# A change to a kernel

A Trainium2 kernel in raw Bass. Each change is traced through the code before it is run; then its result is given, and at the end why.

## The inputs

The reference program's inputs, by name, type and shape:

~~~text
x: float32 [64, 128, 128]
ctx_1024: float32 [64, 120, 128]
L0_xattn_Wq: float32 [128, 128]
L0_xattn_bq: float32 [128]
L0_xattn_Wk: float32 [128, 128]
L0_xattn_bk: float32 [128]
L0_xattn_Wv: float32 [128, 128]
L0_xattn_bv: float32 [128]
L0_ffn_router_w: float32 [8, 128]
L0_ffn_actor_w1: float32 [50, 128]
L0_ffn_actor_b1: float32 [50]
L0_ffn_actor_w2: float32 [6, 50]
L0_ffn_actor_b2: float32 [6]
L0_ffn_gate_w: float32 [8, 336, 128]
L0_ffn_up_w: float32 [8, 336, 128]
L0_ffn_down_w: float32 [8, 128, 336]
~~~

## The kernel

This version passes the check below. Parts that the changes do not touch are left out, as marked.

~~~python
from contextlib import ExitStack
import numpy as np
import concourse.bass as bass
from concourse import mybir
F32 = mybir.dt.float32
F16 = mybir.dt.float16
U32 = mybir.dt.uint32
ALU = mybir.AluOpType
ACT = mybir.ActivationFunctionType
AX = mybir.AxisListType
P = 128
BATCHES, CTX = 64, 120
BB = 4
NT = BB * P
NC = BB * CTX
BLOCKS = BATCHES // BB
EXPERTS, HIDDEN = 8, 336
ROWS = P // EXPERTS
TILES = HIDDEN // ROWS
ACTOR, KMAX = 50, 6
EPS = 1e-5
GELU_C, GELU_A = 0.7978845608028654, 0.044715
SCALE = float(P) ** -0.5
G_BANKS, U_BANKS = 2, 3
RING, HRING = 3, 6
DOWN_LAG = 4
PAIR = 2 * TILES
W_TOP = 256.0
H_SCALE = 2.0 ** -7
S_SCALE = 256.0
ROUTE_STEPS = 16
def program(nc, x, ctx_t, wcols, pcols, bv, b2, w2t, gate_t, up_t, down_t, ident, ident16, sel, tri, iota, out):
# ... lines 33 to 35 left out
    with ExitStack() as stack:
        def sb(name, shape, dt=F32):
            return stack.enter_context(nc.sbuf_tensor(name, shape, dt))
        def sem(name):
            return stack.enter_context(nc.semaphore(name))
        bank = [stack.enter_context(nc.psum_tensor(f"bank{k}", [P, 512], F32)) for k in range(8)]
        wcol_sb = sb("wcol_sb", [P, 3 * P + EXPERTS + ACTOR])
        wq_t, wk_t, wv_t = (wcol_sb[:, k * P:(k + 1) * P] for k in range(3))
        router_t = wcol_sb[:, 3 * P:3 * P + EXPERTS]
        w1_t = wcol_sb[:, 3 * P + EXPERTS:]
        pcol_sb = sb("pcol_sb", [P, 3])
# ... lines 47 to 50 left out
        ident_sb = sb("ident_sb", [P, P])
# ... lines 52 to 55 left out
        eps_sb = sb("eps_sb", [P, BB])
        neg_half = sb("neg_half", [P, BB])
        work = sb("work", [P, 2 * TILES * P])
        raw = [work[:, 0:TILES * P], work[:, TILES * P:], sb("raw_down", [P, TILES * P])[:]]
        w_hi = [sb(f"{n}_hi", [P, TILES * P], F16) for n in ("gate", "up", "down")]
        w_lo = [sb(f"{n}_lo", [P, TILES * P], F16) for n in ("gate", "up", "down")]
        w_abs = sb("w_abs", [P, 3])
        w_top = sb("w_top", [P, 3])
        w_pow = sb("w_pow", [P, 3])
        w_inv = sb("w_inv", [P, 3])
        w_mul = sb("w_mul", [P, 3])
        silu_scale = sb("silu_scale", [P, 1])
        h_scale = sb("h_scale", [P, 1])
        y_scale = sb("y_scale", [P, 2])
        x2_all = sb("x2_all", [P, BLOCKS, BB, P])
        xn_hi = sb("xn_hi", [P, BLOCKS, NT], F16)
        xn_lo = sb("xn_lo", [P, BLOCKS, NT], F16)
        route_exp = sb("route_exp", [P, BLOCKS, BB, EXPERTS])
        actor_log = sb("actor_log", [P, BLOCKS, BB, KMAX])
        x_in = [sb(f"x_in{k}", [P, BB, P]) for k in range(2)]
        ctx_in = [sb(f"ctx_in{k}", [P, NC]) for k in range(2)]
        stats1 = sb("stats1", [P, BB, 6])
        mv1 = [sb(f"mv1_{k}", [P, BB, 2]) for k in range(2)]
        ve1 = sb("ve1", [P, BB])
        rstd1 = sb("rstd1", [P, BB])
        xn_nat = [sb(f"xn_nat{k}", [P, BB, P]) for k in range(2)]
        xb = [sb(f"xb{k}", [P, BB, P]) for k in range(2)]
# ... lines 83 to 86 left out
        neg_max = [sb(f"neg_max{k}", [P, BB]) for k in range(2)]
        probs = sb("probs", [P, BB, CTX])
        sums = [sb(f"sums{k}", [P, BB]) for k in range(2)]
        inv_sum = sb("inv_sum", [P, BB])
        probs_t = sb("probs_t", [CTX, BB * P])
        stats2 = sb("stats2", [P, BB, 6])
        mv2 = [sb(f"mv2_{k}", [P, BB, 2]) for k in range(2)]
        ve2 = sb("ve2", [P, BB])
        rstd2 = [sb(f"rstd2_{k}", [P, BB]) for k in range(2)]
        xn2_nat = sb("xn2_nat", [P, BB, P])
        xn2_t = sb("xn2_t", [P, NT])
        route_max = sb("route_max", [P, BB])
        a_sb = sb("a_sb", [ACTOR, NT])
        shared = [sb(f"shared{k}", [P, NT]) for k in range(5)]
        a_sq, a_poly, a_arg, a_tanh, a_gelu2 = (buf[0:ACTOR, :] for buf in shared)
        al_raw = sb("al_raw", [P, BB, KMAX])
# ... lines 103 to 126 left out
        weights_in = [sem(f"weights_in{k}") for k in range(3)]
# ... lines 128 to 131 left out
        w_stat = sem("w_stat")
        w_all = sem("w_all")
        w_chain = sem("w_chain")
        w_hi_done = sem("w_hi_done")
        w_split = sem("w_split")
        ln1_stats, ln1_mv, ln1_ve, ln1_rstd, xn_ready, xb_ready = (
            sem(n) for n in ("ln1_stats", "ln1_mv", "ln1_ve", "ln1_rstd", "xn_ready", "xb_ready"))
        t1_done, xnt_ready, kp_done, kt_ready, vp_done, v_ready, qp_done, qt_ready = (
            sem(n) for n in ("t1_done", "xnt_ready", "kp_done", "kt_ready", "vp_done", "v_ready", "qp_done",
                             "qt_ready"))
        e_done, max_ready, exp_done, pt_done, ptt_ready, o_done, inv_ready, x2_ready = (
            sem(n) for n in ("e_done", "max_ready", "exp_done", "pt_done", "ptt_ready", "o_done", "inv_ready",
                             "x2_ready"))
        ln2_stats, ln2_mv, ln2_ve, ln2_rstd, xn2_ready, t2_done, xn2t_ready, hi_ready, lo_ready = (
            sem(n) for n in ("ln2_stats", "ln2_mv", "ln2_ve", "ln2_rstd", "xn2_ready", "t2_done", "xn2t_ready",
                             "hi_ready", "lo_ready"))
        ah_done, a_ready, sq_ready, poly_ready, arg_ready, tanh_ready, gelu_ready, al_done, al_add, al_ready = (
            sem(n) for n in ("ah_done", "a_ready", "sq_ready", "poly_ready", "arg_ready", "tanh_ready",
                             "gelu_ready", "al_done", "al_add", "al_ready"))
        r_done, rmax_ready, rsub_ready, rexp_ready = (
            sem(n) for n in ("r_done", "rmax_ready", "rsub_ready", "rexp_ready"))
# ... lines 153 to 159 left out
        N_CONSTS = 11
        def wait(eng, s, value):
            if not isinstance(value, int) or value > 0:
                eng.wait_ge(s, value)
        def live(slot, lag):
            return not isinstance(slot, int) or 0 <= slot - lag < BLOCKS
        def slots(eng, body):
            for s in range(-1, 4):
                body(s, s % 2)
            with eng.Fori(2, BLOCKS // 2 - 1) as i:
                body(2 * i, 0)
                body(2 * i + 1, 1)
            for s in range(BLOCKS - 2, BLOCKS + 3):
                body(s, s % 2)
        block = stack.enter_context(nc.Block())
        @block.sync
        def _(sp):
            for dst, src in ((wcol_sb[:], wcols), (pcol_sb[:], pcols), (ident_sb[:], ident),
                             (bv_sb[:], bv.partition_broadcast(P)), (b2_sb[:], b2.partition_broadcast(P)),
                             (w2_sb[:], w2t), (ident16_sb[:], ident16), (sel_sb[:], sel),
                             (tri_sb[:], tri), (iota_sb[:], iota)):
                sp.dma_start(dst, src).then_inc(consts_in, 16)
            def loads(b, par, n):
                wait(sp, xb_ready, b - 1)
                sp.dma_start(x_in[par][:], x_blocks[b]).then_inc(x_loaded[par], 16)
                wait(sp, vp_done, b - 1)
                sp.dma_start(ctx_in[par][:], ctx_blocks[b]).then_inc(ctx_loaded[par], 16)
            loads(0, 0, 0)
            loads(1, 1, 0)
            for k, w in enumerate((gate_t, up_t, down_t)):
                sp.dma_start(raw[k], w).then_inc(weights_in[k], 16)
            with sp.Fori(1, BLOCKS // 2) as i:
                loads(2 * i, 0, i)
                loads(2 * i + 1, 1, i)
            with sp.Fori(0, BLOCKS // 2) as i:
                for par in range(2):
                    sp.wait_ge(out_ready, 2 * i + par + 1)
                    sp.dma_start(out_blocks[2 * i + par], out_sb[par]).then_inc(stored[par], 16)
            for par in range(2):
                sp.wait_ge(stored[par], 16 * (BLOCKS // 2))
        @block.tensor
        def _(pe):
            mm = nc.tensor.matmul
            def slot(s, par):
                if live(s, 0):
                    pe.wait_ge(xn_ready, s + 1)
                    wait(pe, xn2t_ready, s - 3 + 1)
                    for b in range(BB):
                        last = nc.tensor.transpose(bank[0][:, b * P:(b + 1) * P], xn_nat[par][:, b, :], ident_sb[:])
                    last.then_inc(t1_done, 1)
                if live(s, 1):
                    pe.wait_ge(qt_ready, s)
                    wait(pe, exp_done, BB * (s - 1))
                    for b in range(BB):
                        last = mm(bank[4][:, b * CTX:(b + 1) * CTX], q_t[:, b * P:(b + 1) * P],
                                  k_t[:, b * CTX:(b + 1) * CTX], start=True, stop=True)
                    last.then_inc(e_done, 1)
                if live(s, 0):
                    pe.wait_ge(ctx_loaded[par], 8 * (s - par) + 16)
                    wait(pe, kt_ready, s)
                    wait(pe, rsub_ready, s - 3 + 1)
                    mm(bank[1][:, 0:NC], wk_t, ctx_in[par][:], start=True, stop=True).then_inc(kp_done, 1)
                    wait(pe, v_ready, s)
                    for b in range(BB):
                        last = mm(bank[2][0:CTX, b * P:(b + 1) * P], ctx_in[par][:, b * CTX:(b + 1) * CTX], wv_t,
                                  start=True, stop=True)
                    last.then_inc(vp_done, 1)
                    pe.wait_ge(xnt_ready, s + 1)
                    wait(pe, qt_ready, s)
                    mm(bank[3][:], wq_t, xn_t[:], start=True, stop=True).then_inc(qp_done, 1)
                if live(s, 1):
                    pe.wait_ge(exp_done, BB * s)
                    wait(pe, ptt_ready, s - 1)
                    for b in range(BB):
                        last = nc.tensor.transpose(bank[5][0:CTX, b * P:(b + 1) * P], probs[:, b, :], ident_sb[:])
                    last.then_inc(pt_done, 1)
                if live(s, 2):
                    pe.wait_ge(xn2_ready, s - 1)
                    wait(pe, xnt_ready, s + 1 if not isinstance(s, int) else min(s + 1, BLOCKS))
                    for b in range(BB):
                        last = nc.tensor.transpose(bank[0][:, b * P:(b + 1) * P], xn2_nat[:, b, :], ident_sb[:])
                    last.then_inc(t2_done, 1)
                if live(s, 1):
                    pe.wait_ge(ptt_ready, s)
                    pe.wait_ge(v_ready, s)
# ... lines 245 to 247 left out
                                  v_sb[1 - par][:, b * P:(b + 1) * P], start=True, stop=True)
                    last.then_inc(o_done, 1)
                if live(s, 3):
                    pe.wait_ge(gelu_ready, s - 3 + 1)
                    for b in range(BB):
                        last = mm(bank[7][:, b * KMAX:(b + 1) * KMAX], a_gelu2[:, b * P:(b + 1) * P], w2_sb[:],
                                  start=True, stop=True)
                    last.then_inc(al_done, 1)
                if live(s, 2):
                    pe.wait_ge(xn2t_ready, s - 1)
                    wait(pe, al_add, s - 2)
                    mm(bank[7][0:ACTOR, :], w1_t, xn2_t[:], start=True, stop=True).then_inc(ah_done, 1)
                    wait(pe, kt_ready, s + 1 if not isinstance(s, int) else min(s + 1, BLOCKS))
                    for b in range(BB):
                        last = mm(bank[1][:, NC + b * EXPERTS:NC + (b + 1) * EXPERTS], xn2_t[:, b * P:(b + 1) * P],
                                  router_t, start=True, stop=True)
                    last.then_inc(r_done, 1)
            pe.wait_ge(consts_in, 16 * (N_CONSTS - 1))
            slots(pe, slot)
            def score_transposes(t):
                pe.wait_ge(route_step, ROUTE_STEPS * (t + 1))
                wait(pe, out_ready, t - 2)
                for b in range(BB):
                    last = nc.tensor.transpose(bank[7][0:2 * EXPERTS, :].bitcast(F16)[:, b * P:(b + 1) * P],
                                               score16[:, b, :], ident16_sb[:])
                last.then_inc(st_done, 1)
            def score_broadcast(t):
                pe.wait_ge(st_ready, t + 1)
                mm(bank[7][:], sel_sb[:], score_t[:], start=True, stop=True).then_inc(bc_done, 1)
            def result_transposes(t):
                pe.wait_ge(y_ready, t + 1)
                wait(pe, bc_ready, t + 3 if not isinstance(t, int) else min(t + 3, BLOCKS))
                for b in range(BB):
                    last = nc.tensor.transpose(bank[7][:, b * P:(b + 1) * P], y_sb[:, b * P:(b + 1) * P], ident_sb[:])
                last.then_inc(yt_done, 1)
            def split_product(dst, w, tile, hi, lo, start, stop):
                cols = slice(tile * P, (tile + 1) * P)
                mm(dst, w_hi[w][:, cols], lo, start=start, stop=False)
                mm(dst, w_lo[w][:, cols], hi, start=False, stop=False)
                return mm(dst, w_hi[w][:, cols], hi, start=False, stop=stop)
# ... lines 288 to 311 left out
                        score_broadcast(t + 1)
                    if j == 18 and not (first and par == 0):
                        result_transposes(t - 1)
            pe.wait_ge(w_split, 3)
            pe.wait_ge(lo_ready, BLOCKS)
            pe.wait_ge(hi_ready, BLOCKS)
            pe.wait_ge(al_ready, BLOCKS)
            pe.wait_ge(rsub_ready, BLOCKS)
            pe.wait_ge(x2_ready, BLOCKS)
            score_transposes(0)
# ... lines 322 to 331 left out
        def _(act):
            af = nc.scalar.activation
            def slot(s, par):
                if live(s, 1):
                    pe_prev = 1 - par
                    act.wait_ge(max_ready, s)
                    wait(act, pt_done, s - 1)
                    wait(act, inv_ready, s - 2)
                    for b in range(BB):
                        af(probs[:, b, :], bank[4][:, b * CTX:(b + 1) * CTX], ACT.Exp, bias=neg_max[pe_prev][:, b:b + 1],
                           accum_out=sums[pe_prev][:, b:b + 1]).then_inc(exp_done, 1)
                if live(s, 0):
                    act.wait_ge(t1_done, s + 1)
                    wait(act, qp_done, s)
                    af(xn_t[:], bank[0][:], ACT.Copy).then_inc(xnt_ready, 1)
                    act.wait_ge(kp_done, s + 1)
                    wait(act, e_done, s)
                    af(k_t[:], bank[1][:, 0:NC], ACT.Identity, bias=pcol_sb[:, 1:2]).then_inc(kt_ready, 1)
                    act.wait_ge(qp_done, s + 1)
                    af(q_t[:], bank[3][:], ACT.Identity, bias=bq_scaled[:], scale=SCALE).then_inc(qt_ready, 1)
                if live(s, 3):
                    act.wait_ge(arg_ready, s - 2)
                    wait(act, gelu_ready, s - 3)
                    af(a_tanh, a_arg, ACT.Tanh, scale=GELU_C).then_inc(tanh_ready, 1)
                if live(s, 1):
                    act.wait_ge(pt_done, s)
                    wait(act, o_done, s - 1)
                    af(probs_t[:], bank[5][0:CTX, :], ACT.Copy).then_inc(ptt_ready, 1)
                if live(s, 2):
                    act.wait_ge(t2_done, s - 1)
                    wait(act, r_done, s - 2)
                    wait(act, hi_ready, s - 2)
                    wait(act, lo_ready, s - 2)
                    af(xn2_t[:], bank[0][:], ACT.Copy).then_inc(xn2t_ready, 1)
                    act.wait_ge(ah_done, s - 1)
                    wait(act, gelu_ready, s - 2)
                    af(a_sb[:], bank[7][0:ACTOR, :], ACT.Identity, bias=pcol_sb[0:ACTOR, 2:3]).then_inc(a_ready, 1)
                    act.wait_ge(a_ready, s - 1)
                    wait(act, poly_ready, s - 2)
                    af(a_sq, a_sb[:], ACT.Square, scale=GELU_A ** 0.5).then_inc(sq_ready, 1)
            act.wait_ge(consts_in, 16 * (N_CONSTS - 1))
            act.wait_ge(setup_vec, 2)
            nc.scalar.preload_act_table(ACT.Exp)
            slots(act, slot)
            act.wait_ge(rsub_ready, BLOCKS)
            af(route_exp[:], route_exp[:], ACT.Exp).then_inc(rexp_ready, 1)
            act.wait_ge(w_chain, 4)
            def score_copy(t):
                act.wait_ge(st_done, t + 1)
                wait(act, bc_done, t)
                af(score_t[:], bank[7][0:2 * EXPERTS, :].bitcast(F16)[:, 0:NT], ACT.Copy).then_inc(st_ready, 1)
            def score_spread(t, par):
                act.wait_ge(bc_done, t + 1)
                wait(act, weighted_ready, TILES * (t - 1))
                af(score_bc[par], bank[7][:], ACT.Copy, scale=1.0 / S_SCALE).then_inc(bc_ready, 1)
            def result_copy(t, par):
                act.wait_ge(down_done, TILES * (t + 1))
                wait(act, yt_done, t)
                af(y_sb, bank[5 + par][:], ACT.Copy, scale=y_scale[:, 1:2]).then_inc(y_ready, 1)
            def high_part(i, p):
                tile = PAIR * i + p
                act.wait_ge(hid_ready, tile + 1)
                wait(act, down_done, tile - HRING + 1)
                af(hid_hi[p % HRING][:], hid[p % RING], ACT.Copy).then_inc(hid_hi_ready, 1)
            def pair(i, first):
                for p in range(PAIR):
# ... lines 398 to 422 left out
        def _(pool):
            g = nc.gpsimd
            g.memset(eps_sb[:], EPS).then_inc(setup_pool, 1)
            g.memset(neg_half[:], -0.5).then_inc(setup_pool, 1)
            pool.wait_ge(setup_pool, 2)
            pool.wait_ge(consts_in, 16 * (N_CONSTS - 1))
            def slot(s, par):
                nxt = 1 - par
                if live(s, -1):
                    pool.wait_ge(ln1_mv, s + 2)
                    wait(pool, xn_ready, s + 1)
                    g.tensor_tensor(ve1[:], mv1[nxt][:, :, 1], eps_sb[:], ALU.add).then_inc(ln1_ve, 1)
                    pool.wait_ge(ln1_ve, s + 2)
                    g.tensor_tensor(rstd1[:], ve1[:], neg_half[:], ALU.pow).then_inc(ln1_rstd, 1)
                    pool.wait_ge(ln1_rstd, s + 2)
                    wait(pool, t1_done, s)
                if live(s, 3):
                    pool.wait_ge(sq_ready, s - 2)
                    wait(pool, arg_ready, s - 3)
                    g.tensor_tensor(a_poly, a_sq, a_sb[:], ALU.mult).then_inc(poly_ready, 1)
                if live(s, -1):
                    for b in range(BB):
                        last = g.tensor_scalar(xn_nat[nxt][:, b, :], x_in[nxt][:, b, :], mv1[nxt][:, b, 0:1],
                                               rstd1[:, b:b + 1], ALU.subtract, ALU.mult)
                    last.then_inc(xn_ready, 1)
                if live(s, 3):
                    pool.wait_ge(poly_ready, s - 2)
                    wait(pool, tanh_ready, s - 3)
                    g.tensor_tensor(a_arg, a_poly, a_sb[:], ALU.add).then_inc(arg_ready, 1)
                if live(s, -1):
                    wait(pool, x2_ready, s)
                    g.tensor_tensor(xb[nxt][:], x_in[nxt][:], bv_sb[:].unsqueeze(1).broadcast_to([P, BB, P]), ALU.add)\
                        .then_inc(xb_ready, 1)
                if live(s, 1):
                    pool.wait_ge(ln2_mv, s)
                    wait(pool, ln2_rstd, s - 1)
                    g.tensor_tensor(ve2[:], mv2[1 - par][:, :, 1], eps_sb[:], ALU.add).then_inc(ln2_ve, 1)
                    pool.wait_ge(ln2_ve, s)
                    wait(pool, xn2_ready, s - 2)
                    g.tensor_tensor(rstd2[1 - par][:], ve2[:], neg_half[:], ALU.pow).then_inc(ln2_rstd, 1)
                if live(s, 2):
                    pool.wait_ge(hi_ready, s - 1)
                    g.tensor_tensor(xn_lo[:, s - 2, :], xn2_t[:], xn_hi[:, s - 2, :], ALU.subtract).then_inc(lo_ready, 1)
            slots(pool, slot)
            pool.wait_ge(w_stat, 3)
            g.partition_all_reduce(w_top[:], w_abs[:], P, bass.bass_isa.ReduceOp.max).then_inc(w_all, 1)
            with pool.Fori(0, BLOCKS // 2) as i:
                for p in range(PAIR):
                    par, j = divmod(p, TILES)
                    tile = PAIR * i + p
                    if j == 0:
                        pool.wait_ge(bc_ready, 2 * i + par + 1)
                    pool.wait_ge(silu_ready, tile + 1)
                    pool.wait_ge(up_done, tile + 1)
                    g.tensor_tensor(weighted[p % RING], silu[p % RING], score_bc[par], ALU.mult)\
                        .then_inc(weighted_ready, 1)
        @block.vector
        def _(dve):
            v = nc.vector
            def slot(s, par):
                if live(s, 2):
                    dve.wait_ge(ln2_rstd, s - 1)
                    wait(dve, t2_done, s - 2)
                    for b in range(BB):
                        last = v.tensor_scalar(xn2_nat[:, b, :], x2_all[:, s - 2, b, :], mv2[par][:, b, 0:1],
                                               rstd2[par][:, b:b + 1], ALU.subtract, ALU.mult)
                    last.then_inc(xn2_ready, 1)
                if live(s, 1):
                    dve.wait_ge(e_done, s)
                    wait(dve, exp_done, BB * (s - 2))
                    v.tensor_reduce(neg_max[1 - par][:], bank[4][:, 0:NC].rearrange("p (b n) -> p b n", b=BB), AX.X,
                                    ALU.max, negate=True).then_inc(max_ready, 1)
                nxt = 1 - par
                if live(s, -1):
                    wait(dve, ln1_mv, s + 1)
                    dve.wait_ge(x_loaded[nxt], 8 * (s + 1 - nxt) + 16)
                    for b in range(BB):
                        last = v.bn_stats(stats1[:, b, :], x_in[nxt][:, b, :])
                    last.then_inc(ln1_stats, 1)
                    dve.wait_ge(ln1_stats, s + 2)
                    wait(dve, xn_ready, s)
                if live(s, 0):
                    dve.wait_ge(vp_done, s + 1)
                    wait(dve, o_done, s - 1)
                    v.tensor_copy(v_sb[par][:], bank[2][0:CTX, :]).then_inc(v_ready, 1)
                if live(s, -1):
                    for b in range(BB):
                        last = v.bn_aggr(mv1[nxt][:, b, :], stats1[:, b, :])
                    last.then_inc(ln1_mv, 1)
                if live(s, 3):
                    dve.wait_ge(tanh_ready, s - 2)
                    wait(dve, al_done, s - 3)
                    v.scalar_tensor_tensor(a_gelu2, a_tanh, 1.0, a_sb[:], ALU.add, ALU.mult)\
                        .then_inc(gelu_ready, 1)
                if live(s, 2):
                    dve.wait_ge(xn2t_ready, s - 1)
                    v.tensor_copy(xn_hi[:, s - 2, :], xn2_t[:]).then_inc(hi_ready, 1)
                if live(s, 3):
                    dve.wait_ge(al_done, s - 2)
                    wait(dve, al_ready, s - 3)
                    v.scalar_tensor_tensor(al_raw[:], bank[7][:, 0:BB * KMAX].rearrange("p (b k) -> p b k", b=BB), 0.5,
                                           b2_sb[:].unsqueeze(1).broadcast_to([P, BB, KMAX]), ALU.mult, ALU.add)\
                        .then_inc(al_add, 1)
                    dve.wait_ge(al_add, s - 2)
                    v.tensor_scalar(actor_log[:, s - 3, :, :], al_raw[:], -30.0, 30.0, ALU.max, ALU.min)\
                        .then_inc(al_ready, 1)
                if live(s, 1):
                    dve.wait_ge(exp_done, BB * s)
                    wait(dve, x2_ready, s - 1)
                    v.reciprocal(inv_sum[:], sums[1 - par][:]).then_inc(inv_ready, 1)
                    dve.wait_ge(o_done, s)
                    dve.wait_ge(xb_ready, s)
                    dve.wait_ge(inv_ready, s)
                    for b in range(BB):
                        last = v.scalar_tensor_tensor(x2_all[:, s - 1, b, :], bank[6][:, b * P:(b + 1) * P],
                                                      inv_sum[:, b:b + 1], xb[1 - par][:, b, :], ALU.mult, ALU.add)
                    last.then_inc(x2_ready, 1)
                    dve.wait_ge(x2_ready, s)
                    wait(dve, ln2_mv, s - 1)
                if live(s, 2):
                    logits = bank[1][:, NC:NC + BB * EXPERTS].rearrange("p (b e) -> p b e", b=BB)
                    dve.wait_ge(r_done, s - 1)
                    wait(dve, rsub_ready, s - 2)
                    v.tensor_reduce(route_max[:], logits, AX.X, ALU.max).then_inc(rmax_ready, 1)
                if live(s, 1):
                    for b in range(BB):
# ... lines 549 to 551 left out
                if live(s, 2):
                    dve.wait_ge(rmax_ready, s - 1)
                    v.tensor_tensor(route_exp[:, s - 2, :, :], logits,
                                    route_max[:].unsqueeze(2).broadcast_to([P, BB, EXPERTS]), ALU.subtract)\
                        .then_inc(rsub_ready, 1)
                if live(s, 1):
                    for b in range(BB):
                        last = v.bn_aggr(mv2[1 - par][:, b, :], stats2[:, b, :])
                    last.then_inc(ln2_mv, 1)
            dve.wait_ge(consts_in, 16 * (N_CONSTS - 1))
            v.tensor_scalar(bq_scaled[:], pcol_sb[:, 0:1], SCALE, None, ALU.mult).then_inc(setup_vec, 2)
            slots(dve, slot)
            for k in range(3):
                dve.wait_ge(weights_in[k], 16)
                v.tensor_reduce(w_abs[:, k:k + 1], raw[k], AX.X, ALU.max, apply_absolute_value=True)\
                    .then_inc(w_stat, 1)
            dve.wait_ge(w_all, 1)
            v.tensor_scalar(w_pow[:], w_top[:], 1e-30, None, ALU.max).then_inc(w_chain, 1)
            dve.wait_ge(w_chain, 1)
            v.tensor_scalar(w_pow[:].bitcast(U32), w_pow[:].bitcast(U32), 0x7F800000, None, ALU.bitwise_and)\
                .then_inc(w_chain, 1)
            dve.wait_ge(w_chain, 2)
            v.reciprocal(w_inv[:], w_pow[:]).then_inc(w_chain, 1)
            dve.wait_ge(w_chain, 3)
            v.tensor_scalar(w_mul[:], w_inv[:], W_TOP / 2, None, ALU.mult).then_inc(w_split, 1)
            v.tensor_scalar(silu_scale[:], w_pow[:, 0:1], 2 / W_TOP, None, ALU.mult)
            v.tensor_scalar(h_scale[:], w_inv[:, 0:1], H_SCALE / 2, None, ALU.mult)
            v.tensor_scalar(y_scale[:, 0:1], w_pow[:, 0:1], w_pow[:, 1:2], 8.0 / (W_TOP * W_TOP * H_SCALE),
                            ALU.mult, ALU.mult).then_inc(w_split, 1)
            dve.wait_ge(w_split, 2)
            v.tensor_scalar(y_scale[:, 1:2], y_scale[:, 0:1], w_pow[:, 2:3], None, ALU.mult).then_inc(w_chain, 1)
            for k in range(3):
                v.tensor_scalar(w_hi[k][:], raw[k], w_mul[:, k:k + 1], None, ALU.mult).then_inc(w_hi_done, 1)
                dve.wait_ge(w_hi_done, k + 1)
                last = v.scalar_tensor_tensor(w_lo[k][:], raw[k], w_mul[:, k:k + 1], w_hi[k][:], ALU.mult,
                                              ALU.subtract)
            last.then_inc(w_split, 1)
            def step(ins, t, n):
                ins.then_inc(route_step, 1)
                dve.wait_ge(route_step, ROUTE_STEPS * t + n)
            def over(col, n):
                return col.unsqueeze(2).broadcast_to([P, BB, n])
            def route_probs(t):
                step(v.tensor_reduce(p_sum[:], route_exp[:, t, :, :], AX.X, ALU.add), t, 1)
                step(v.reciprocal(p_inv[:], p_sum[:]), t, 2)
                step(v.tensor_tensor(prob[:], route_exp[:, t, :, :], over(p_inv[:], EXPERTS), ALU.mult), t, 3)
# ... lines 598 to 619 left out
            def result(t, par):
                dve.wait_ge(yt_done, t + 1)
                if not isinstance(t, int) or t >= 2:
                    dve.wait_ge(stored[par], 8 * (t - par))
                v.tensor_tensor(out_sb[par], bank[7][:].rearrange("p (b d) -> p b d", b=BB), x2_all[:, t, :, :],
                                ALU.add).then_inc(out_ready, 1)
            def low_part(i, p):
                tile = PAIR * i + p
                dve.wait_ge(hid_hi_ready, tile + 1)
                v.tensor_tensor(hid_lo[p % HRING][:], hid[p % RING], hid_hi[p % HRING][:], ALU.subtract)\
                    .then_inc(hid_lo_ready, 1)
# ... lines 631 to 666 left out
def kernel(x, ctx_1024, L0_xattn_Wq, L0_xattn_bq, L0_xattn_Wk, L0_xattn_bk, L0_xattn_Wv, L0_xattn_bv,
# ... lines 668 to 671 left out
    def units(w):
        w = np.asarray(w).reshape(EXPERTS, TILES, ROWS, P)
        return w.transpose(3, 1, 0, 2).reshape(P, TILES * P)
# ... lines 675 to 700 left out
    args = [nc.dram_tensor(f"in_{n}", a.shape, mybir.dt.from_np(a.dtype), kind="ExternalInput").ap()
            for n, a in arrays.items()]
    args.append(nc.dram_tensor("out", (BATCHES * P, P), F32, kind="ExternalOutput").ap())
# ... lines 704 to 707 left out
~~~

## The check

Each version is built for the chip and then run in the instruction-level simulator with its race detector on. The run must end, and the outputs must be finite and agree with the reference within bounds. A version can fail by a data race, a semaphore race, a deadlock, NaN or inf, wrong values, a read of memory that it has not written, or a refusal by the build. The simulator fills memory that was never written with NaN and refuses most reads of bytes that still belong to an earlier tile. The race detector takes semaphore waits and drains, with what follows from them, as order. Queue order serves between TensorE's matmuls and transposes, except in the row-tile case below; on another engine it does not order a compute instruction's write after an earlier compute instruction's read, whatever the distance. It also counts as data races, when nothing orders them, two engines on one PSUM bank and 32-partition quadrant, reads included; two matmuls from different row tiles of one tiling mode into one bank and quadrant; and two Pool instructions in which different Q7 cores both read or both write the same 16 partitions, the cores being counted from each operand's start partition. A wait on an engine's compute instruction covers its earlier compute instructions. Most reads of SBUF or PSUM bytes last written under another tensor's name are refused, padding included.

## Change 1, to the kernel above

~~~diff
--- before.py
+++ after.py
@@ -93,10 +93,10 @@
         mv2 = [sb(f"mv2_{k}", [P, BB, 2]) for k in range(2)]
         ve2 = sb("ve2", [P, BB])
         rstd2 = [sb(f"rstd2_{k}", [P, BB]) for k in range(2)]
-        xn2_nat = sb("xn2_nat", [P, BB, P])
+        xn2_nat = [sb(f"xn2_nat{k}", [P, BB, P]) for k in range(2)]
         xn2_t = sb("xn2_t", [P, NT])
         route_max = sb("route_max", [P, BB])
-        a_sb = sb("a_sb", [ACTOR, NT])
+        a_sb = [sb(f"a_sb{k}", [ACTOR, NT]) for k in range(2)]
         shared = [sb(f"shared{k}", [P, NT]) for k in range(5)]
         a_sq, a_poly, a_arg, a_tanh, a_gelu2 = (buf[0:ACTOR, :] for buf in shared)
         al_raw = sb("al_raw", [P, BB, KMAX])
@@ -200,13 +200,9 @@
         @block.tensor
         def _(pe):
             mm = nc.tensor.matmul
+            def upto(s, lag):
+                return min(s - lag + 1, BLOCKS) if isinstance(s, int) else s - lag + 1
             def slot(s, par):
-                if live(s, 0):
-                    pe.wait_ge(xn_ready, s + 1)
-                    wait(pe, xn2t_ready, s - 3 + 1)
-                    for b in range(BB):
-                        last = nc.tensor.transpose(bank[0][:, b * P:(b + 1) * P], xn_nat[par][:, b, :], ident_sb[:])
-                    last.then_inc(t1_done, 1)
                 if live(s, 1):
                     pe.wait_ge(qt_ready, s)
                     wait(pe, exp_done, BB * (s - 1))
@@ -215,6 +211,11 @@
                                   k_t[:, b * CTX:(b + 1) * CTX], start=True, stop=True)
                     last.then_inc(e_done, 1)
                 if live(s, 0):
+                    pe.wait_ge(xn_ready, s + 1)
+                    wait(pe, xn2t_ready, s - 3 + 1)
+                    for b in range(BB):
+                        last = nc.tensor.transpose(bank[0][:, b * P:(b + 1) * P], xn_nat[par][:, b, :], ident_sb[:])
+                    last.then_inc(t1_done, 1)
                     pe.wait_ge(ctx_loaded[par], 8 * (s - par) + 16)
                     wait(pe, kt_ready, s)
                     wait(pe, rsub_ready, s - 3 + 1)
@@ -224,6 +225,13 @@
                         last = mm(bank[2][0:CTX, b * P:(b + 1) * P], ctx_in[par][:, b * CTX:(b + 1) * CTX], wv_t,
                                   start=True, stop=True)
                     last.then_inc(vp_done, 1)
+                if live(s, 2):
+                    pe.wait_ge(xn2_ready, s - 1)
+                    wait(pe, xnt_ready, upto(s, 0))
+                    for b in range(BB):
+                        last = nc.tensor.transpose(bank[0][:, b * P:(b + 1) * P], xn2_nat[par][:, b, :], ident_sb[:])
+                    last.then_inc(t2_done, 1)
+                if live(s, 0):
                     pe.wait_ge(xnt_ready, s + 1)
                     wait(pe, qt_ready, s)
                     mm(bank[3][:], wq_t, xn_t[:], start=True, stop=True).then_inc(qp_done, 1)
@@ -234,11 +242,14 @@
                         last = nc.tensor.transpose(bank[5][0:CTX, b * P:(b + 1) * P], probs[:, b, :], ident_sb[:])
                     last.then_inc(pt_done, 1)
                 if live(s, 2):
-                    pe.wait_ge(xn2_ready, s - 1)
-                    wait(pe, xnt_ready, s + 1 if not isinstance(s, int) else min(s + 1, BLOCKS))
-                    for b in range(BB):
-                        last = nc.tensor.transpose(bank[0][:, b * P:(b + 1) * P], xn2_nat[:, b, :], ident_sb[:])
-                    last.then_inc(t2_done, 1)
+                    pe.wait_ge(xn2t_ready, s - 1)
+                    wait(pe, al_add, s - 3)
+                    mm(bank[7][0:ACTOR, :], w1_t, xn2_t[:], start=True, stop=True).then_inc(ah_done, 1)
+                    wait(pe, kt_ready, upto(s, 0))
+                    for b in range(BB):
+                        last = mm(bank[1][:, NC + b * EXPERTS:NC + (b + 1) * EXPERTS], xn2_t[:, b * P:(b + 1) * P],
+                                  router_t, start=True, stop=True)
+                    last.then_inc(r_done, 1)
                 if live(s, 1):
                     pe.wait_ge(ptt_ready, s)
                     pe.wait_ge(v_ready, s)
@@ -248,20 +259,12 @@
                                   v_sb[1 - par][:, b * P:(b + 1) * P], start=True, stop=True)
                     last.then_inc(o_done, 1)
                 if live(s, 3):
-                    pe.wait_ge(gelu_ready, s - 3 + 1)
+                    pe.wait_ge(gelu_ready, s - 2)
+                    wait(pe, a_ready, upto(s, 2))
                     for b in range(BB):
                         last = mm(bank[7][:, b * KMAX:(b + 1) * KMAX], a_gelu2[:, b * P:(b + 1) * P], w2_sb[:],
                                   start=True, stop=True)
                     last.then_inc(al_done, 1)
-                if live(s, 2):
-                    pe.wait_ge(xn2t_ready, s - 1)
-                    wait(pe, al_add, s - 2)
-                    mm(bank[7][0:ACTOR, :], w1_t, xn2_t[:], start=True, stop=True).then_inc(ah_done, 1)
-                    wait(pe, kt_ready, s + 1 if not isinstance(s, int) else min(s + 1, BLOCKS))
-                    for b in range(BB):
-                        last = mm(bank[1][:, NC + b * EXPERTS:NC + (b + 1) * EXPERTS], xn2_t[:, b * P:(b + 1) * P],
-                                  router_t, start=True, stop=True)
-                    last.then_inc(r_done, 1)
             pe.wait_ge(consts_in, 16 * (N_CONSTS - 1))
             slots(pe, slot)
             def score_transposes(t):
@@ -312,7 +315,7 @@
                         score_broadcast(t + 1)
                     if j == 18 and not (first and par == 0):
                         result_transposes(t - 1)
-            pe.wait_ge(w_split, 3)
+            pe.wait_ge(w_split, 5)
             pe.wait_ge(lo_ready, BLOCKS)
             pe.wait_ge(hi_ready, BLOCKS)
             pe.wait_ge(al_ready, BLOCKS)
@@ -347,34 +350,36 @@
                     act.wait_ge(kp_done, s + 1)
                     wait(act, e_done, s)
                     af(k_t[:], bank[1][:, 0:NC], ACT.Identity, bias=pcol_sb[:, 1:2]).then_inc(kt_ready, 1)
+                if live(s, 2):
+                    act.wait_ge(t2_done, s - 1)
+                    wait(act, r_done, s - 2)
+                    wait(act, hi_ready, s - 2)
+                    wait(act, lo_ready, s - 2)
+                    af(xn2_t[:], bank[0][:], ACT.Copy).then_inc(xn2t_ready, 1)
+                if live(s, 0):
                     act.wait_ge(qp_done, s + 1)
                     af(q_t[:], bank[3][:], ACT.Identity, bias=bq_scaled[:], scale=SCALE).then_inc(qt_ready, 1)
                 if live(s, 3):
                     act.wait_ge(arg_ready, s - 2)
                     wait(act, gelu_ready, s - 3)
                     af(a_tanh, a_arg, ACT.Tanh, scale=GELU_C).then_inc(tanh_ready, 1)
+                    act.wait_ge(rsub_ready, s - 2)
+                    af(route_exp[:, s - 3, :, :], route_exp[:, s - 3, :, :], ACT.Exp).then_inc(rexp_ready, 1)
                 if live(s, 1):
                     act.wait_ge(pt_done, s)
                     wait(act, o_done, s - 1)
                     af(probs_t[:], bank[5][0:CTX, :], ACT.Copy).then_inc(ptt_ready, 1)
                 if live(s, 2):
-                    act.wait_ge(t2_done, s - 1)
-                    wait(act, r_done, s - 2)
-                    wait(act, hi_ready, s - 2)
-                    wait(act, lo_ready, s - 2)
-                    af(xn2_t[:], bank[0][:], ACT.Copy).then_inc(xn2t_ready, 1)
                     act.wait_ge(ah_done, s - 1)
-                    wait(act, gelu_ready, s - 2)
-                    af(a_sb[:], bank[7][0:ACTOR, :], ACT.Identity, bias=pcol_sb[0:ACTOR, 2:3]).then_inc(a_ready, 1)
+                    wait(act, gelu_ready, s - 3)
+                    af(a_sb[par][:], bank[7][0:ACTOR, :], ACT.Identity, bias=pcol_sb[0:ACTOR, 2:3]).then_inc(a_ready, 1)
                     act.wait_ge(a_ready, s - 1)
                     wait(act, poly_ready, s - 2)
-                    af(a_sq, a_sb[:], ACT.Square, scale=GELU_A ** 0.5).then_inc(sq_ready, 1)
+                    af(a_sq, a_sb[par][:], ACT.Square, scale=GELU_A ** 0.5).then_inc(sq_ready, 1)
             act.wait_ge(consts_in, 16 * (N_CONSTS - 1))
             act.wait_ge(setup_vec, 2)
             nc.scalar.preload_act_table(ACT.Exp)
             slots(act, slot)
-            act.wait_ge(rsub_ready, BLOCKS)
-            af(route_exp[:], route_exp[:], ACT.Exp).then_inc(rexp_ready, 1)
             act.wait_ge(w_chain, 4)
             def score_copy(t):
                 act.wait_ge(st_done, t + 1)
@@ -428,44 +433,37 @@
             pool.wait_ge(consts_in, 16 * (N_CONSTS - 1))
             def slot(s, par):
                 nxt = 1 - par
-                if live(s, -1):
-                    pool.wait_ge(ln1_mv, s + 2)
-                    wait(pool, xn_ready, s + 1)
-                    g.tensor_tensor(ve1[:], mv1[nxt][:, :, 1], eps_sb[:], ALU.add).then_inc(ln1_ve, 1)
-                    pool.wait_ge(ln1_ve, s + 2)
-                    g.tensor_tensor(rstd1[:], ve1[:], neg_half[:], ALU.pow).then_inc(ln1_rstd, 1)
-                    pool.wait_ge(ln1_rstd, s + 2)
-                    wait(pool, t1_done, s)
                 if live(s, 3):
                     pool.wait_ge(sq_ready, s - 2)
                     wait(pool, arg_ready, s - 3)
-                    g.tensor_tensor(a_poly, a_sq, a_sb[:], ALU.mult).then_inc(poly_ready, 1)
-                if live(s, -1):
-                    for b in range(BB):
-                        last = g.tensor_scalar(xn_nat[nxt][:, b, :], x_in[nxt][:, b, :], mv1[nxt][:, b, 0:1],
-                                               rstd1[:, b:b + 1], ALU.subtract, ALU.mult)
-                    last.then_inc(xn_ready, 1)
-                if live(s, 3):
+                    g.tensor_tensor(a_poly, a_sq, a_sb[nxt][:], ALU.mult).then_inc(poly_ready, 1)
                     pool.wait_ge(poly_ready, s - 2)
                     wait(pool, tanh_ready, s - 3)
-                    g.tensor_tensor(a_arg, a_poly, a_sb[:], ALU.add).then_inc(arg_ready, 1)
+                    g.tensor_tensor(a_arg, a_poly, a_sb[nxt][:], ALU.add).then_inc(arg_ready, 1)
                 if live(s, -1):
+                    pool.wait_ge(ln1_mv, s + 2)
+                    wait(pool, ln1_rstd, s + 1)
+                    g.tensor_tensor(ve1[:], mv1[nxt][:, :, 1], eps_sb[:], ALU.add).then_inc(ln1_ve, 1)
+                    pool.wait_ge(ln1_ve, s + 2)
+                    wait(pool, xn_ready, s + 1)
+                    g.tensor_tensor(rstd1[:], ve1[:], neg_half[:], ALU.pow).then_inc(ln1_rstd, 1)
                     wait(pool, x2_ready, s)
                     g.tensor_tensor(xb[nxt][:], x_in[nxt][:], bv_sb[:].unsqueeze(1).broadcast_to([P, BB, P]), ALU.add)\
                         .then_inc(xb_ready, 1)
+                if live(s, 2):
+                    pool.wait_ge(hi_ready, s - 1)
+                    g.tensor_tensor(xn_lo[:, s - 2, :], xn2_t[:], xn_hi[:, s - 2, :], ALU.subtract).then_inc(lo_ready, 1)
                 if live(s, 1):
                     pool.wait_ge(ln2_mv, s)
                     wait(pool, ln2_rstd, s - 1)
-                    g.tensor_tensor(ve2[:], mv2[1 - par][:, :, 1], eps_sb[:], ALU.add).then_inc(ln2_ve, 1)
+                    g.tensor_tensor(ve2[:], mv2[nxt][:, :, 1], eps_sb[:], ALU.add).then_inc(ln2_ve, 1)
                     pool.wait_ge(ln2_ve, s)
                     wait(pool, xn2_ready, s - 2)
-                    g.tensor_tensor(rstd2[1 - par][:], ve2[:], neg_half[:], ALU.pow).then_inc(ln2_rstd, 1)
-                if live(s, 2):
-                    pool.wait_ge(hi_ready, s - 1)
-                    g.tensor_tensor(xn_lo[:, s - 2, :], xn2_t[:], xn_hi[:, s - 2, :], ALU.subtract).then_inc(lo_ready, 1)
+                    g.tensor_tensor(rstd2[nxt][:], ve2[:], neg_half[:], ALU.pow).then_inc(ln2_rstd, 1)
+                if isinstance(s, int) and s == 3:
+                    pool.wait_ge(w_stat, 3)
+                    g.partition_all_reduce(w_top[:], w_abs[:], P, bass.bass_isa.ReduceOp.max).then_inc(w_all, 1)
             slots(pool, slot)
-            pool.wait_ge(w_stat, 3)
-            g.partition_all_reduce(w_top[:], w_abs[:], P, bass.bass_isa.ReduceOp.max).then_inc(w_all, 1)
             with pool.Fori(0, BLOCKS // 2) as i:
                 for p in range(PAIR):
                     par, j = divmod(p, TILES)
@@ -479,20 +477,45 @@
         @block.vector
         def _(dve):
             v = nc.vector
+            def weight_magnitude(k):
+                dve.wait_ge(weights_in[k], 16)
+                v.tensor_reduce(w_abs[:, k:k + 1], raw[k], AX.X, ALU.max, apply_absolute_value=True)\
+                    .then_inc(w_stat, 1)
+            def weight_scales():
+                dve.wait_ge(w_all, 1)
+                v.tensor_scalar(w_pow[:], w_top[:], 1e-30, None, ALU.max).then_inc(w_chain, 1)
+                dve.wait_ge(w_chain, 1)
+                v.tensor_scalar(w_pow[:].bitcast(U32), w_pow[:].bitcast(U32), 0x7F800000, None, ALU.bitwise_and)\
+                    .then_inc(w_chain, 1)
+                dve.wait_ge(w_chain, 2)
+                v.reciprocal(w_inv[:], w_pow[:]).then_inc(w_chain, 1)
+                dve.wait_ge(w_chain, 3)
+                v.tensor_scalar(w_mul[:], w_inv[:], W_TOP / 2, None, ALU.mult).then_inc(w_split, 1)
+                v.tensor_scalar(silu_scale[:], w_pow[:, 0:1], 2 / W_TOP, None, ALU.mult)
+                v.tensor_scalar(h_scale[:], w_inv[:, 0:1], H_SCALE / 2, None, ALU.mult)
+                v.tensor_tensor(y_scale[:, 0:1], w_pow[:, 0:1], w_pow[:, 1:2], ALU.mult).then_inc(w_split, 1)
+                dve.wait_ge(w_split, 2)
+                v.tensor_scalar(y_scale[:, 1:2], y_scale[:, 0:1], w_pow[:, 2:3], 8.0 / (W_TOP * W_TOP * H_SCALE),
+                                ALU.mult, ALU.mult).then_inc(w_chain, 1)
+            def weight_parts(k):
+                v.tensor_scalar(w_hi[k][:], raw[k], w_mul[:, k:k + 1], None, ALU.mult).then_inc(w_hi_done, 1)
+                dve.wait_ge(w_hi_done, k + 1)
+                v.scalar_tensor_tensor(w_lo[k][:], raw[k], w_mul[:, k:k + 1], w_hi[k][:], ALU.mult, ALU.subtract)\
+                    .then_inc(w_split, 1)
             def slot(s, par):
+                nxt = 1 - par
+                if live(s, 1):
+                    dve.wait_ge(e_done, s)
+                    wait(dve, exp_done, BB * (s - 2))
+                    v.tensor_reduce(neg_max[nxt][:], bank[4][:, 0:NC].rearrange("p (b n) -> p b n", b=BB), AX.X,
+                                    ALU.max, negate=True).then_inc(max_ready, 1)
                 if live(s, 2):
                     dve.wait_ge(ln2_rstd, s - 1)
-                    wait(dve, t2_done, s - 2)
-                    for b in range(BB):
-                        last = v.tensor_scalar(xn2_nat[:, b, :], x2_all[:, s - 2, b, :], mv2[par][:, b, 0:1],
+                    wait(dve, t2_done, s - 3)
+                    for b in range(BB):
+                        last = v.tensor_scalar(xn2_nat[par][:, b, :], x2_all[:, s - 2, b, :], mv2[par][:, b, 0:1],
                                                rstd2[par][:, b:b + 1], ALU.subtract, ALU.mult)
                     last.then_inc(xn2_ready, 1)
-                if live(s, 1):
-                    dve.wait_ge(e_done, s)
-                    wait(dve, exp_done, BB * (s - 2))
-                    v.tensor_reduce(neg_max[1 - par][:], bank[4][:, 0:NC].rearrange("p (b n) -> p b n", b=BB), AX.X,
-                                    ALU.max, negate=True).then_inc(max_ready, 1)
-                nxt = 1 - par
                 if live(s, -1):
                     wait(dve, ln1_mv, s + 1)
                     dve.wait_ge(x_loaded[nxt], 8 * (s + 1 - nxt) + 16)
@@ -509,14 +532,53 @@
                     for b in range(BB):
                         last = v.bn_aggr(mv1[nxt][:, b, :], stats1[:, b, :])
                     last.then_inc(ln1_mv, 1)
+                if live(s, 2):
+                    dve.wait_ge(xn2t_ready, s - 1)
+                    v.tensor_copy(xn_hi[:, s - 2, :], xn2_t[:]).then_inc(hi_ready, 1)
                 if live(s, 3):
                     dve.wait_ge(tanh_ready, s - 2)
                     wait(dve, al_done, s - 3)
-                    v.scalar_tensor_tensor(a_gelu2, a_tanh, 1.0, a_sb[:], ALU.add, ALU.mult)\
+                    v.scalar_tensor_tensor(a_gelu2, a_tanh, 1.0, a_sb[nxt][:], ALU.add, ALU.mult)\
                         .then_inc(gelu_ready, 1)
-                if live(s, 2):
-                    dve.wait_ge(xn2t_ready, s - 1)
-                    v.tensor_copy(xn_hi[:, s - 2, :], xn2_t[:]).then_inc(hi_ready, 1)
+                if live(s, -1):
+                    dve.wait_ge(ln1_rstd, s + 2)
+                    wait(dve, t1_done, s)
+                    for b in range(BB):
+                        last = v.tensor_scalar(xn_nat[nxt][:, b, :], x_in[nxt][:, b, :], mv1[nxt][:, b, 0:1],
+                                               rstd1[:, b:b + 1], ALU.subtract, ALU.mult)
+                    last.then_inc(xn_ready, 1)
+                if live(s, 1):
+                    dve.wait_ge(exp_done, BB * s)
+                    wait(dve, x2_ready, s - 1)
+                    v.reciprocal(inv_sum[:], sums[nxt][:]).then_inc(inv_ready, 1)
+                    dve.wait_ge(o_done, s)
+                    dve.wait_ge(xb_ready, s)
+                    dve.wait_ge(inv_ready, s)
+                    for b in range(BB):
+                        last = v.scalar_tensor_tensor(x2_all[:, s - 1, b, :], bank[6][:, b * P:(b + 1) * P],
+                                                      inv_sum[:, b:b + 1], xb[nxt][:, b, :], ALU.mult, ALU.add)
+                    last.then_inc(x2_ready, 1)
+                    dve.wait_ge(x2_ready, s)
+                    wait(dve, ln2_mv, s - 1)
+                if live(s, 2):
+                    logits = bank[1][:, NC:NC + BB * EXPERTS].rearrange("p (b e) -> p b e", b=BB)
+                    dve.wait_ge(r_done, s - 1)
+                    wait(dve, rsub_ready, s - 2)
+                    v.tensor_reduce(route_max[:], logits, AX.X, ALU.max).then_inc(rmax_ready, 1)
+                if live(s, 1):
+                    for b in range(BB):
+                        last = v.bn_stats(stats2[:, b, :], x2_all[:, s - 1, b, :])
+                    last.then_inc(ln2_stats, 1)
+                    dve.wait_ge(ln2_stats, s)
+                if live(s, 2):
+                    dve.wait_ge(rmax_ready, s - 1)
+                    v.tensor_tensor(route_exp[:, s - 2, :, :], logits,
+                                    route_max[:].unsqueeze(2).broadcast_to([P, BB, EXPERTS]), ALU.subtract)\
+                        .then_inc(rsub_ready, 1)
+                if live(s, 1):
+                    for b in range(BB):
+                        last = v.bn_aggr(mv2[nxt][:, b, :], stats2[:, b, :])
+                    last.then_inc(ln2_mv, 1)
                 if live(s, 3):
                     dve.wait_ge(al_done, s - 2)
                     wait(dve, al_ready, s - 3)
@@ -526,66 +588,15 @@
                     dve.wait_ge(al_add, s - 2)
                     v.tensor_scalar(actor_log[:, s - 3, :, :], al_raw[:], -30.0, 30.0, ALU.max, ALU.min)\
                         .then_inc(al_ready, 1)
-                if live(s, 1):
-                    dve.wait_ge(exp_done, BB * s)
-                    wait(dve, x2_ready, s - 1)
-                    v.reciprocal(inv_sum[:], sums[1 - par][:]).then_inc(inv_ready, 1)
-                    dve.wait_ge(o_done, s)
-                    dve.wait_ge(xb_ready, s)
-                    dve.wait_ge(inv_ready, s)
-                    for b in range(BB):
-                        last = v.scalar_tensor_tensor(x2_all[:, s - 1, b, :], bank[6][:, b * P:(b + 1) * P],
-                                                      inv_sum[:, b:b + 1], xb[1 - par][:, b, :], ALU.mult, ALU.add)
-                    last.then_inc(x2_ready, 1)
-                    dve.wait_ge(x2_ready, s)
-                    wait(dve, ln2_mv, s - 1)
-                if live(s, 2):
-                    logits = bank[1][:, NC:NC + BB * EXPERTS].rearrange("p (b e) -> p b e", b=BB)
-                    dve.wait_ge(r_done, s - 1)
-                    wait(dve, rsub_ready, s - 2)
-                    v.tensor_reduce(route_max[:], logits, AX.X, ALU.max).then_inc(rmax_ready, 1)
-                if live(s, 1):
-                    for b in range(BB):
-                        last = v.bn_stats(stats2[:, b, :], x2_all[:, s - 1, b, :])
-                    last.then_inc(ln2_stats, 1)
-                    dve.wait_ge(ln2_stats, s)
-                if live(s, 2):
-                    dve.wait_ge(rmax_ready, s - 1)
-                    v.tensor_tensor(route_exp[:, s - 2, :, :], logits,
-                                    route_max[:].unsqueeze(2).broadcast_to([P, BB, EXPERTS]), ALU.subtract)\
-                        .then_inc(rsub_ready, 1)
-                if live(s, 1):
-                    for b in range(BB):
-                        last = v.bn_aggr(mv2[1 - par][:, b, :], stats2[:, b, :])
-                    last.then_inc(ln2_mv, 1)
+                if isinstance(s, int) and 0 <= s < 3:
+                    weight_magnitude(s)
+                if isinstance(s, int) and s == BLOCKS:
+                    weight_scales()
+                if isinstance(s, int) and s >= BLOCKS:
+                    weight_parts(s - BLOCKS)
             dve.wait_ge(consts_in, 16 * (N_CONSTS - 1))
             v.tensor_scalar(bq_scaled[:], pcol_sb[:, 0:1], SCALE, None, ALU.mult).then_inc(setup_vec, 2)
             slots(dve, slot)
-            for k in range(3):
-                dve.wait_ge(weights_in[k], 16)
-                v.tensor_reduce(w_abs[:, k:k + 1], raw[k], AX.X, ALU.max, apply_absolute_value=True)\
-                    .then_inc(w_stat, 1)
-            dve.wait_ge(w_all, 1)
-            v.tensor_scalar(w_pow[:], w_top[:], 1e-30, None, ALU.max).then_inc(w_chain, 1)
-            dve.wait_ge(w_chain, 1)
-            v.tensor_scalar(w_pow[:].bitcast(U32), w_pow[:].bitcast(U32), 0x7F800000, None, ALU.bitwise_and)\
-                .then_inc(w_chain, 1)
-            dve.wait_ge(w_chain, 2)
-            v.reciprocal(w_inv[:], w_pow[:]).then_inc(w_chain, 1)
-            dve.wait_ge(w_chain, 3)
-            v.tensor_scalar(w_mul[:], w_inv[:], W_TOP / 2, None, ALU.mult).then_inc(w_split, 1)
-            v.tensor_scalar(silu_scale[:], w_pow[:, 0:1], 2 / W_TOP, None, ALU.mult)
-            v.tensor_scalar(h_scale[:], w_inv[:, 0:1], H_SCALE / 2, None, ALU.mult)
-            v.tensor_scalar(y_scale[:, 0:1], w_pow[:, 0:1], w_pow[:, 1:2], 8.0 / (W_TOP * W_TOP * H_SCALE),
-                            ALU.mult, ALU.mult).then_inc(w_split, 1)
-            dve.wait_ge(w_split, 2)
-            v.tensor_scalar(y_scale[:, 1:2], y_scale[:, 0:1], w_pow[:, 2:3], None, ALU.mult).then_inc(w_chain, 1)
-            for k in range(3):
-                v.tensor_scalar(w_hi[k][:], raw[k], w_mul[:, k:k + 1], None, ALU.mult).then_inc(w_hi_done, 1)
-                dve.wait_ge(w_hi_done, k + 1)
-                last = v.scalar_tensor_tensor(w_lo[k][:], raw[k], w_mul[:, k:k + 1], w_hi[k][:], ALU.mult,
-                                              ALU.subtract)
-            last.then_inc(w_split, 1)
             def step(ins, t, n):
                 ins.then_inc(route_step, 1)
                 dve.wait_ge(route_step, ROUTE_STEPS * t + n)
~~~

### Trace

1. The hunks in order.
   - `xn2_nat` and `a_sb` become pairs, adding 2048 bytes each per partition.
   - PE: the block-s transposes into bank 0 move behind the energies. The `xn2_nat[par]` transposes move before the query product. The `w1_t` and router products move up, with `al_add` at s - 3. The bank 7 logits add a wait on `a_ready`. The tail waits `w_split` 5.
   - ACT: the `xn2_t` copy moves up, `a_sb[par]` is used, and the route Exp runs per block in slots, so `rexp_ready` reaches 16.
   - Pool: the `xn_nat` write is removed, `rstd1` now waits `xn_ready` s + 1, the xb and ln2 parts are reordered, and the all-reduce moves to slot 3.
   - DVE: it gains the `xn_nat` write. The weight work is spread over slots 0 to 2 and 64 to 66. The `y_scale` factor moves to the second product, and the logits clamp moves to the slot's end.

2. Space. The growth is 4096 bytes. The printed large buffers come to about 172,000 bytes of roughly 208 KiB. Several allocations are left out, so the total cannot be formed. Nothing printed points to overflow.

3. Bank 0. At slot s, PE waits `xn2t_ready` s - 2, which is the copy of block s - 3, made in slot s - 1. At s = 5 that is 3, the tile transposed in slot 4. The second transpose waits `xnt_ready` `upto(s, 0)`: 6 at s = 5, and 16 at s = 16 and 17. ACT's reads are therefore finished before each PE write. The `xn_t` copy waits `qp_done` s, and the `xn2_t` copy waits `r_done`, `hi_ready` and `lo_ready` s - 2. The router follows the `w1_t` product on PE, so `r_done` covers both reads.

4. Bank 7. In slot 5 the `w1_t` product waits `al_add` 2, raised at the end of DVE slot 4 for block 1, the last reader. The logits product then waits `a_ready` 4, so ACT has read block 3's hidden row. In slot 18, `upto(18, 2)` is 17, capped to 16, which ACT reaches. No collision is left here.

5. `a_sb` parity. ACT writes `a_sb[par]` for block s - 2 in slot s. Pool and DVE read `a_sb[nxt]` in slot s + 1, which is the same buffer. At s = 6 the rewrite waits `gelu_ready` 3, covering block 2. Pool's reads precede that through `arg_ready` and `tanh_ready`. `a_sq` waits `poly_ready` s - 2, and that also holds.

6. `xn2_nat` parity. DVE writes block s - 2 after `t2_done` s - 3. At s = 5, block 3 goes over block 1 and count 2 covers block 1. PE reads index `par` in the same slot. Closed.

7. Can the slots deadlock? In slot s, Pool stops at `wait(pool, x2_ready, s)`. DVE needs `ln1_rstd` s + 2, raised earlier in the same Pool slot, and `xb_ready` s, from Pool slot s - 2. `o_done` s needs `xn2t_ready` s - 1, whose copy needs `lo_ready` s - 2 from Pool slot s - 1. The `tanh_ready` that DVE needs follows `arg_ready`, which stands at the head of the Pool slot. ACT's route Exp needs `rsub_ready` s - 2 from DVE slot s - 1. No cycle appears. Pool at slot 3 waits `w_stat` 3, which DVE gives at the ends of slots 0, 1 and 2.

8. Weights. `w_split` gets 2 from the scales and 3 from the parts, so 5 matches PE's wait. `w_mul` is read after `dve.wait_ge(w_split, 2)`. `y_scale` keeps the same total factor in column 1. Column 0 loses the constant, and no printed line outside the chain reads it. Consumers of `rexp_ready` are in left-out lines, and no guess is made about them.

9. The moved `xn_nat` write, output side. `wait(dve, t1_done, s)` frees the buffer of block s - 1. `rstd1` is rewritten only after `xn_ready` s + 1. The rewrite of `mv1[nxt]` follows the kept `wait(dve, xn_ready, s)`, so the same-engine write after read is ordered by a wait.

10. Input side: who protects `x_in[nxt]` until DVE has read it? The loader says `wait(sp, xb_ready, b - 1)` and then writes `x_in[par]`. Before the change, the Pool `xn_nat` read came ahead of Pool's xb instruction, so `xb_ready` covered both. Now `xb_ready` covers Pool's read only, unless Pool itself waited for DVE.

11. Middle trip, b = 8. The load needs `xb_ready` 7, the xb of block 6 in Pool slot 5. That instruction waited `x2_ready` 5. DVE raises the fifth `x2_ready` in slot 5, after writing `xn_nat` for block 6. The read is covered, and the same holds for every b from 4 up.

12. First trip, b = 2. `sp.Fori(1, ...)` with i = 1 calls `loads(2, 0, 1)`, which waits `xb_ready` 1. That is the xb of block 0 in Pool slot -1.
    - Pool's waits there are `ln1_mv` 1 and `ln1_ve` 1. The calls with `ln1_rstd` 0, `xn_ready` 0 and `x2_ready` -1 emit nothing, because `wait` skips values that are not positive.
    - DVE slot -1 waits `ln1_rstd` 1 and then reads `x_in[0]` four times before `xn_ready` 1.
    - Once `rstd1` is done, Pool's xb and DVE's normalisation run side by side. After xb, the DMA of block 2 may overwrite `x_in[0]`.
    - SP's earlier instructions are the constant loads, loads 0 and 1 and the weight loads, with no wait on `xn_ready` or anything that follows it. `vp_done` is waited only after the x load has been issued.

    No chain orders DVE's read of `x_in[0]` before the DMA write.

13. b = 3. `xb_ready` 2 comes from Pool slot 0, which waited `xn_ready` 1 and skipped `x2_ready` 0. SP has also passed `vp_done` 1. Neither covers the `xn_nat` read of block 1 from `x_in[1]`, so the same gap exists there. The Trainium skill's overview page "Trainium Architecture — The Big Picture" has engines running in parallel and synchronizing only through semaphores.

14. Weighing. The steady state is closed by `x2_ready`, but in the first two blocks that wait disappears. The missing order belongs to the wait graph, so a detector that works from waits meets it on any timing. It comes at the third x load, before any later stage matters. Values might well stay right, since the DMA is slow, but the race check comes first. The forecast is a data race on `x_in[0]` between DVE's `xn_nat` read of block 0 and the DMA of block 2.

Verdict before the run: it fails with a data race (chance of passing: 5 in 100).

### Result

The version failed with a data race.

~~~text
RaceCondition: Single-core race (core 0)
WRITE(x_in0) without proper synchronization with prior op READ(x_in0) which is DVE instruction #10, but this WRITE is only synchronized with DVE instructions through #9. The current op is SDMA packets on HWDGE queue of SP (qSPDynamicHW) engines 0,1,2,3,4,5,6,7,8,9,10,11,12,13,14,15 (#17 on engine 0).
Prior Instruction I-4000 : DVE TensorScalarPtr wait:S[ln1_rstd]>=1 out=[dt.float32@xn_nat0_set:[[512, 128], [1, 128]]] in=[dt.float32@x_in0_set:[[512, 128], [1, 128]], dt.float32@mv1_0_set:[[8, 128], [1, 1]], dt.float32@rstd1_set:[[4, 128], [1, 1]]] op0=AluOpType.subtract reverse0=False op1=AluOpType.mult reverse1=False apply_transpose=False is_tensor_scalar_addr=False is_scalar_tensor_tensor=False is_tensor_tensor_scan=False negate_second_output=False 
Current Instruction I-83 :  SP DMACopy out=[dt.float32@x_in0_set:[[512, 128], [128, 4], [1, 128]], R64[SP_bcreg0_lo:SP_bcreg0_hi]] in=[dt.float32@in_x_set:R[SP_tmp_81][[128, 128], [16384, 4], [1, 128]], R64[SP_bcreg0_lo:SP_bcreg0_hi]] queue=qSPDynamicHW mode=Copy oob_is_err=True cce_op=AluOpType.bypass single_packet=False ant_dge_precooked=True  update:S[x_loaded0]+=16
~~~

## Trying a fix

Steps 12 and 13 found this: the prior read I-4000 on `x_in0`, DVE instruction #10, is block 0's first normalisation; I-83 is block 2's load, covered only through #9. The loader needs `xn_ready` b - 1, which closes both parities on every trip.

~~~diff
--- before.py
+++ after.py
@@ -182,4 +182,5 @@
             def loads(b, par, n):
                 wait(sp, xb_ready, b - 1)
+                wait(sp, xn_ready, b - 1)
                 sp.dma_start(x_in[par][:], x_blocks[b]).then_inc(x_loaded[par], 16)
                 wait(sp, vp_done, b - 1)
~~~

Count b - 1 covers DVE's normalisation through block b - 2, the buffer's previous tenant; blocks 0 and 1 emit no wait. DVE raises that count in slot b - 3, which needs only loads up to b - 2, so no cycle forms. No space or total changes. The remaining risk is a later fault hidden by this one, likely in left-out consumers of `rexp_ready` or in the aliases of the shared buffers. Chance of passing: 85 in 100.

The patched version passed the check.

The pass confirms that the added wait removes the race on `x_in0`; the patched version was not run on a chip. `x_in1`, mended by the same line, was never reported. The patch keeps the whole change. It gives up only the overlap of loads 2 and 3 with the normalisations, since `x2_ready` already orders later loads. A Pool wait on `xn_ready` s + 2 before xb would also serve, with more order.

## Why change 1 failed

The checker's rule decides: a DMA write must follow an engine's earlier compute reads of its bytes through semaphore waits and drains, with what follows from them. Before the change, Pool issued the `xn_nat` reads ahead of xb, so `xb_ready` covered both readers. The Trainium skill's overview, "Trainium Architecture — The Big Picture", calls unsynced access a real hazard. A chip could thus normalise block 2's data as block 0's. This was not run on a chip.

The trace in hindsight. The forecast was right, and step 12 decided it.

One side number is false. Step 1 says "64 to 66" for the late weight work. `BLOCKS = BATCHES // BB` is 16, so the slots are 16 to 18. It does not touch the finding.

The patched version settles the doubts over space and deadlock in steps 2 and 7, and the left-out `rexp_ready` consumers of step 8, as far as the check reaches. Step 13's gap is real in the code, though no run reported it; the patched version closes it with `xn_ready` 2. Step 14's "Values might well stay right" is a guess, not run.

To carry over. When one of several reads of a DMA-filled buffer moves to another engine, check that the refill's wait still covers that read. Test the first trips by hand, where guards such as `wait(pool, x2_ready, s)` emit nothing.
